# A change to a kernel

A Trainium2 kernel in raw Bass. Each change is traced through the code before it is run; then its result is given, and at the end why.

## The inputs

From the reference program:

~~~python
kernel_name = 'mk_flamingo_gated_d4_seqx_r8_8a6472'
~~~

The reference program's inputs, by name, type and shape:

~~~text
x: float32 [4, 512, 128]
ctx_1024: float32 [4, 77, 128]
mask_BxSxS2_bk0: bool [4, 512, 77]
mask_Bx1x1xS2_bf1: bool [4, 1, 1, 77]
g_xattn: float32 [4]
g_ffn: float32 [4]
L0_xattn_Wq: float32 [128, 128]
L0_xattn_bq: float32 [128]
L0_xattn_Wk: float32 [128, 128]
L0_xattn_bk: float32 [128]
L0_xattn_Wv: float32 [128, 128]
L0_xattn_bv: float32 [128]
L0_xattn_Wo: float32 [128, 128]
L0_xattn_bo: float32 [128]
L0_ffn_router_w: float32 [128, 8]
L0_ffn_router_b: float32 [8]
L0_ffn_expert_w: float32 [8, 128, 128]
L0_ffn_expert_b: float32 [8, 128]
L1_xattn_Wq: float32 [128, 128]
L1_xattn_Wk: float32 [128, 128]
L1_xattn_Wv: float32 [128, 128]
L1_xattn_gq: float32 [128]
L1_xattn_bq: float32 [128]
L1_xattn_gk: float32 [128]
L1_xattn_bk: float32 [128]
L1_xattn_gv: float32 [128]
L1_xattn_bv: float32 [128]
L1_ffn_gate_w: float32 [8, 128]
L1_ffn_wg: float32 [8, 512, 128]
L1_ffn_bg: float32 [8, 512]
L1_ffn_wi: float32 [8, 512, 128]
L1_ffn_bi: float32 [8, 512]
L1_ffn_wo: float32 [8, 128, 512]
L1_ffn_bo: float32 [8, 128]
L2_xattn_Wq: float32 [128, 1024]
L2_xattn_bq: float32 [1024]
L2_xattn_Wk: float32 [128, 1024]
L2_xattn_bk: float32 [1024]
L2_xattn_Wv: float32 [128, 1024]
L2_xattn_bv: float32 [1024]
L2_xattn_Wo: float32 [1024, 128]
L2_xattn_bo: float32 [128]
L2_ffn_g1: float32 [128]
L2_ffn_Wq: float32 [128, 128]
L2_ffn_Wdkv: float32 [128, 64]
L2_ffn_Wuk: float32 [64, 128]
L2_ffn_Wuv: float32 [64, 128]
L2_ffn_Wo: float32 [128, 128]
L2_ffn_g2: float32 [128]
L2_ffn_gate_w: float32 [128, 8]
L2_ffn_w1: float32 [8, 128, 256]
L2_ffn_w2: float32 [8, 256, 128]
L3_xattn_w_q: float32 [128, 128]
L3_xattn_b_q: float32 [128]
L3_xattn_w_k: float32 [128, 128]
L3_xattn_b_k: float32 [128]
L3_xattn_w_v: float32 [128, 128]
L3_xattn_b_v: float32 [128]
L3_xattn_w_o: float32 [128, 128]
L3_xattn_b_o: float32 [128]
L3_ffn_Wp1: float32 [128, 128]
L3_ffn_bp1: float32 [128]
L3_ffn_Wp2: float32 [128, 8]
L3_ffn_bp2: float32 [8]
L3_ffn_W1: float32 [8, 128, 256]
L3_ffn_b1: float32 [8, 256]
L3_ffn_W2: float32 [8, 256, 128]
L3_ffn_b2: float32 [8, 128]
L3_ffn_Wo: float32 [128, 128]
L3_ffn_bo: float32 [128]
~~~

## The kernel

This version passes the check below. Parts that the changes do not touch are left out, as marked.

~~~python
import numpy as np
import concourse.bass as bass
from concourse import mybir
from contextlib import ExitStack
F32 = mybir.dt.float32
BF16 = mybir.dt.bfloat16
F16 = mybir.dt.float16
U8 = mybir.dt.uint8
ALU = mybir.AluOpType
ACT = mybir.ActivationFunctionType
AX = mybir.AxisListType
B, S, D = 4, 512, 128
KEYS = 77
H, HD = 16, 8
HD2 = 64
P = 128
TB = S // P
NT = B * TB
HK = H * KEYS
CK = B * KEYS
NC = -(-HK // P)
# ... lines 22 to 35 left out
X0, F0, X1, F1, X2, MLA, MOE, X3, F3 = range(9)
KV1 = 2
ROUNDS = {X0: 1, F0: 1, X1: 2, F1: 1, X2: 1, MLA: 2, MOE: 1, X3: 1, F3: 1}
TURNED = {X0: 1, F0: 1, X1: 2, F1: 1, X2: 1, MLA: 1, MOE: 1, X3: 1, F3: 1}
# ... lines 40 to 43 left out
X_NEW = {X0: NT, F0: B + NT, X1: NT, F1: B + NT * E, X2: NT, MLA: B, MOE: NT * E, X3: B + NT, F3: B}
XNEW0 = {s: 2 + sum(X_NEW[i] for i in range(s)) for s in range(10)}
LAYER = {X0: 0, X1: 1, X2: 2, X3: 3}
KV_PS0 = {X0: 0, X1: 2, X2: 3, X3: 3 + H}
KV_SB0 = {X0: 0, X2: 2, X3: 2 + H}
FOLD = {X0: 0, X1: 1, X3: 2}
UNIT0 = {F1: 0, MOE: B * E * J1}
# ... lines 51 to 58 left out
def skewed_loop(eng, steps, total, unroll):
    deep = max(lag for _, lag in steps)
    turns = (total - deep) // unroll
    t = 0
    while t < total + deep:
        if t == deep and turns > 1:
            with eng.Fori(0, turns) as g:
                for i in range(unroll):
                    for f, lag in steps:
                        f(Tile(g, unroll, t + i - lag))
            t += turns * unroll
        else:
            for f, lag in steps:
                if 0 <= t - lag < total:
                    f(Tile(None, unroll, t - lag))
            t += 1
# ... lines 75 to 81 left out
GROUPS = {
    "a": [("ident", P), ("hm", H), ("desc", E), ("gates", 8), ("ctxT", CK),
          ("0wq", D), ("0wk", D), ("0wv", D), ("0wo", D), ("0b", 3), ("0bo", D)],
    "b": [("0we", E * D), ("0eb", D), ("0rw", E), ("0rb", E),
          ("1wq", D), ("1wkv", 2 * D), ("1gb", 6), ("1gw", E), ("1bo", D)],
    "c": [("2wqT", 8 * D), ("2wk", 8 * D), ("2wv", 8 * D), ("2wo", 8 * D), ("2b", 24), ("2bo", D), ("2cm", KEYS)],
    "d": [("mwq", D), ("mwd", LAT), ("mwuk", D), ("mwuv", D), ("mwo", D), ("mg", 2), ("mgw", E), ("mcm", P)],
    "e": [("3wq", D), ("3wk", D), ("3wv", D), ("3wo", D), ("3b", 3), ("3bo", D), ("rot", P),
# ... lines 90 to 101 left out
def build(nc, x_in, packed, w_ffn1, w_moe, w_ffn3, rope, mask1, mask3, out):
    ctx = ExitStack()
    with ctx:
# ... lines 105 to 109 left out
        def w(name, rows=P):
            a, n = PLACE[name]
            return W[0:rows, a:a + n]
        x = sb("x", [P, NT, D])
# ... lines 114 to 120 left out
        VW = sb("VW", [P, B, NC, D])
        VBD = sb("VBD", [P, HK])
        att = sb("att", [P, 4, HK])
        PT = sb("PT", [P, 2, NC, P])
        C = sb("C", [P, B * HK])
        U = sb("U", [P, 3 * E * HID1])
        mask_u8 = sb("mask_u8", [P, NT * KEYS], U8)
        mask3_u8 = sb("mask3_u8", [P, CK], U8)
# ... lines 129 to 133 left out
        stats = sb("stats", [P, NT, 6])
        mv = sb("mv", [P, NT, 2])
        ve = sb("ve", [P, NT])
        msq = sb("msq", [P, NT])
        rstd = sb("rstd", [P, NT])
# ... lines 139 to 144 left out
        o_sum = sb("o_sum", [P, TB, VE])
        w_all = sb("w_all", [P, NT, E])
        w_c = sb("w_c", [P, TB, E])
        G3 = sb("G3", [P, 6, B, E])
        hp_s = sb("hp_s", [P, B])
        m4 = sb("m4", [P, B, E])
        r_s = att[:, :, :].rearrange("p a n -> p (a n)")[:, 4096:4096 + S].rearrange("p (i d) -> p i d", d=D)
        att_flat = att[:, :, :].rearrange("p a n -> p (a n)")
        wT_s = att_flat[0:E, 2 * HK:2 * HK + B * S].rearrange("e (i p) -> e i p", p=P)
# ... lines 154 to 163 stand in the diff
        vT2 = att[:, 2:4, :].rearrange("p a n -> p (a n)").rearrange("p (c n) -> p c n", n=CK)
        VWT = U[:, 4096:4096 + B * HK].rearrange("p (b n) -> p b n", b=B)
        y = U[:, 9100:9100 + NT * D].rearrange("p (t d) -> p t d", d=D)
        cosT = U[:, 11264:11264 + S]
        sinT = U[:, 11264 + S:11264 + 2 * S]
        WG1 = U[:, 0:E * HID1].rearrange("p (e n) -> p e n", e=E)
        WI1 = U[:, E * HID1:2 * E * HID1].rearrange("p (e n) -> p e n", e=E)
        WO1 = U[:, 2 * E * HID1:3 * E * HID1].rearrange("p (e j d) -> p e j d", e=E, d=D)
        bgi = sb("bgi", [P, 2, E, J1])
        W1M = U[:, 0:E * HID2].rearrange("p (e n) -> p e n", e=E)
        W2M = U[:, E * HID2:2 * E * HID2].rearrange("p (e j d) -> p e j d", e=E, d=D)
        W3F = U[:, 4096:4096 + E * SEL].rearrange("p (e n) -> p e n", e=E)
        mneg = C[:, 0:NT * KEYS].rearrange("p (t k) -> p t k", k=KEYS)
        KT = C[:, 0:B * S]
        VP = KBD[:, :, :].rearrange("p b n -> p (b n)")[:, 0:NT * H * PIECES * VE // 2].bitcast(BF16)\
            .rearrange("p (t h c d) -> p t h c d", h=H, c=PIECES, d=VE)
# ... lines 180 to 186 stand in the diff
        o_s = C[:, B * S:2 * B * S].rearrange("p (t d) -> p t d", d=D)
        c_s = C[:, B * S:2 * B * S]
        R0 = 12 * NT * E
        sg = att_flat[:, R0:R0 + 2 * S].rearrange("p (a n) -> p a n", a=2)
        hh = att_flat[:, R0 + 2 * S:R0 + 4 * S].rearrange("p (a n) -> p a n", a=2)
        sel = att[:, 0:2, 0:SEL]
        wide = PT[:, :, 0:E, :]
        hsum = PT[:, :, E, :]
        ps = ctx.enter_context(nc.psum_tensor("ps", [P, 8, BANK], F32))
# ... lines 196 to 210 left out
        kbd, vbd, vw_ps, vw_sb, vw_bo = map(sem, ("kbd_done", "vbd_done", "vw_ps", "vw_sb", "vw_bo"))
# ... lines 212 to 225 left out
        h3_ps, h3_sb, r3_ps, r3_sb, o3_ps, fin = map(sem, ("h3_ps", "h3_sb", "r3_ps", "r3_sb", "o3_ps", "fin"))
        stored, scratch_w = sem("stored"), sem("w_staged")
        CREDITS = [(turned, 1), (turned_sb, 1), (vw_ps, 2), (vw_sb, 1), (e0_ps, 2), (e0_read, 2), (e0_summed, 2), (gated, 2), (down_ps, 2),
                   (m_expd, 4), (m_probsT, 3), (m_normed, 1), (m_summed, 1), (m_scores, 8), (m_probsT_ps, 6), (m_attn, 2),
                   (x_new, 2), (scores, 2), (scores_read, 1), (shifted, 1), (expd, 2), (probs, 2), (probsT_ps, 6),
                   (probsT, 3), (attn_out, 2)]
        def tiles_before(s):
            return LAYER[s] * NT
        def wait(eng, sm, value):
# ... lines 235 to 240 stand in the diff
            return bass.ds(b * TB + i, n)
        def cols(b, n=S):
            return bass.ds(b * n, n)
        def batch(t, b):
            v = t[:, bass.ds(b, 1)]
            return v.rearrange("p b n -> p (b n)") if len(v.shape) == 3 else v.rearrange("p b c n -> p (b c n)")
        def heads(a):
            return a.rearrange("p (h k) -> p h k", k=KEYS)
        def over_keys(a):
# ... lines 250 to 257 left out
        def starts(eng, s):
            if s > X0:
# ... lines 260 to 262 left out
        def _(sp):
# ... lines 264 to 279 left out
            sp.wait_ge(x_new, XNEW0[X2])
# ... lines 281 to 290 left out
        def _(pe):
            mm = pe.matmul
            ident = w("ident")
            pe.wait_ge(ld["a"], 16)
            def turn(nth, rounds, rows=P, s=None, b=0):
# ... lines 296 to 299 left out
                for i in range(TB):
                    t = pe.transpose(ps[:, bank, i * rows:(i + 1) * rows], xn_at[nth % 2][0:rows, i, :],
                                     ident[0:rows, 0:rows])
# ... lines 303 to 316 left out
            def route(s, b, weight):
                turned_copied(s, b)
                for i in range(TB):
                    t = mm(ps[:, 6, (b * TB + i) * E:(b * TB + i + 1) * E],
                           FT[:, (b * TB + i) * P:(b * TB + i + 1) * P], weight, start=True, stop=True)
                t.then_inc(router_ps, 1)
            def weighted_bias(n, rows):
                pe.wait_ge(w_ready, n + 1)
                for b in range(B):
                    for i in range(TB):
                        t = pe.transpose(ps[0:E, 2 + b, i * P:(i + 1) * P], w_all[:, b * TB + i, :], ident)
                    t.then_inc(wT_ps, 1)
                for b in range(B):
                    pe.wait_ge(wT_sb, n * B + b + 1)
                    for i in range(TB):
                        t = mm(ps[:, 2 + b, i * D:(i + 1) * D], wT_s[:, b * TB + i, :], rows, start=True, stop=True)
                    t.then_inc(wb_ps, 1)
            def fold_values(s, wo, b):
                n = FOLD[s] * B + b
                pe.wait_ge(vbd, n + 1)
# ... lines 337 to 343 stand in the diff
                starts(pe, s)
                if s in (X0, X3):
                    l = LAYER[s]
                    pe.wait_ge(ld["a" if s == X0 else "e"], 16)
                    mm(ps[:, 0, 0:CK], w(f"{l}wk"), w("ctxT"), start=True, stop=True).then_inc(kv_ps, 1)
                    mm(ps[:, 1, 0:CK], w(f"{l}wv"), w("ctxT"), start=True, stop=True).then_inc(kv_ps, 1)
                    pe.wait_ge(kv_sb, KV_SB0[s] + 2)
# ... lines 351 to 358 stand in the diff
                               w("ctxT")[:, b * KEYS:(b + 1) * KEYS], w("1wkv"), start=True, stop=True)
# ... lines 360 to 367 stand in the diff
                        if u >= 6:
                            pe.wait_ge(kv_sb, KV_SB0[X2] + u - 5)
                        wt = w("2wk") if u % 2 == 0 else w("2wv")
                        c = u // 2
                        mm(ps[:, u % 6, 0:CK], wt[:, c * D:(c + 1) * D], w("ctxT"), start=True, stop=True)\
                            .then_inc(kv_ps, 1)
                    pe.wait_ge(kv_sb, KV_SB0[X2] + H)
                    for u in range(3 * H):
# ... lines 376 to 380 left out
                        lhs = (w("2wqT")[rows, c * D:(c + 1) * D],
                               w("2b")[rows, c:c + 1].to_broadcast([HD2, P]),
                               w("2wo")[rows, c * D:(c + 1) * D])[k]
                        rhs = (kT2, kT2, vT2)[k][rows, c, :]
                        mm(ps[:, u % 6, 0:CK], lhs, rhs, start=True, stop=True).then_inc(fold_ps, 1)
                    pe.wait_ge(fold_act, 3 * H // 2)
                    pe.wait_ge(fold_dve, 3 * H // 2)
                    for b in range(B):
                        if b >= 2:
                            pe.wait_ge(fold_act, 3 * H // 2 + b - 1)
                        for c in range(NC):
                            m = P if c < NC - 1 else LAST
                            k = 3 * (b % 2) + c // 4
                            t = pe.transpose(ps[0:m, k, (c % 4) * D:(c % 4 + 1) * D], VWT[:, b, c * P:c * P + m],
                                             ident)
                        t.then_inc(fold_ps, 1)
            def cross(s):
                n0 = tiles_before(s)
                def score(t):
                    pe.wait_ge(staged, t.n + n0 + 1)
                    if s in (X1, X2):
                        pe.wait_ge(scores_read, t.n + (LAYER[s] - 1) * NT + 1)
                    else:
                        pe.wait_ge(shifted, t.n + n0 + 1)
                    causal = s == X2 and t.k % TB == 0
                    for c in range(3):
                        a, z = c * BANK, min((c + 1) * BANK, HK)
                        m = mm(flat[:, a:z], qs[:, t.slot(2), :], batch(KBD, t.group)[:, a:z],
                               start=True, stop=not (causal or s == X3))
                        if causal:
                            m = mm(flat[:, a:z], identb[:, :], cmaskb[:, a:z], start=False, stop=True)
                        if s == X3:
                            m = mm(flat[:, a:z], identb[:, :], batch(nb3, t.group)[:, a:z], start=False, stop=True)
# ... lines 414 to 419 stand in the diff
                            m = P if c < NC - 1 else LAST
# ... lines 421 to 427 stand in the diff
                        for c in range(4 * k, min(4 * k + 4, NC)):
                            m = P if c < NC - 1 else LAST
                            q = mm(ps[:, 6 + t.slot(2), 0:D], PT[0:m, t.slot(2), c, :],
                                   batch(VW, t.group)[0:m, c * D:(c + 1) * D], start=(c == 0), stop=(c == NC - 1))
                    q.then_inc(attn_out, 1)
                if s != X2:
# ... lines 434 to 446 stand in the diff
                bias = 1 if s == F1 else 0
                per = E * TB + bias
                x0 = XNEW0[s]
                pe.wait_ge(x_new, x0)
                def chunk(c):
                    def up(u):
                        e, j = divmod(u, J)
                        if s == F1:
# ... lines 455 to 457 left out
                        t = mm(ps[:, u % 2, :], wg[:, e, j * P:(j + 1) * P], FT[:, cols(c)], start=True, stop=True)
                        if wi is not None:
                            t = mm(ps[:, 2 + u % 2, :], wi[:, e, j * P:(j + 1) * P], FT[:, cols(c)],
                                   start=True, stop=True)
                        t.then_inc(up_ps, 1)
                    def down(u):
# ... lines 464 to 470 left out
                        for i in range(TB):
                            t = mm(ps[:, 4 + e % 2, i * D:(i + 1) * D], hh[:, u % 2, i * P:(i + 1) * P], wo[:, e, j, :],
# ... lines 473 to 475 left out
                    for u in range(1, units):
                        up(u)
                        if s == F1 and u == 1:
                            pe.wait_ge(scratch_w, c + 1)
                            for i in range(TB):
                                t = pe.transpose(ps[0:E, 6, i * P:(i + 1) * P], w_c[:, i, :], ident)
                            t.then_inc(wT_ps, 1)
                        down(u - 1)
                        if s == F1 and u == 2:
                            pe.wait_ge(wT_sb, c + B + 1)
                            for i in range(TB):
                                t = mm(ps[:, 7, i * D:(i + 1) * D], wT_c[:, i, :], w("1bo", E), start=True, stop=True)
                            t.then_inc(wb_ps, 1)
                    down(units - 1)
                with pe.Fori(0, B) as c:
                    chunk(c)
            keys_values(X0)
            def q0(b):
# ... lines 494 to 501 stand in the diff
            weighted_bias(0, w("0eb", E))
            def experts0(t):
                pe.wait_ge(e0_staged, t.n + 1)
                pe.wait_ge(e0_read, t.n + 1)
                for c in range(2):
                    m = mm(ps[:, 6 * t.slot(2) + c, :], qs[:, t.slot(2), :], w("0we")[:, c * BANK:(c + 1) * BANK],
                           start=True, stop=True)
                m.then_inc(e0_ps, 1)
            skewed_loop(pe, [(experts0, 0)], NT, TB)
            keys_values(X1)
            def q1(b):
                turned_copied(X1, b)
                for i in range(TB):
# ... lines 515 to 521 stand in the diff
            cross(X1)
            prepare(F1, lambda b: route(F1, b, w("1gw")))
            pe.wait_ge(ld["f1"], 16)
            experts(F1, J1, WG1, WI1, WO1)
            keys_values(X2)
            prepare(X2, None)
            cross(X2)
            pe.wait_ge(ld["d"], 16)
            def latents(b):
                turned_copied(MLA, b)
                mm(ps[:, 6, :], w("mwq"), xnT_s[:, :], start=True, stop=True).then_inc(mla_ps, 1)
                mm(ps[0:LAT, 5, :], w("mwd"), xnT_s[:, :], start=True, stop=True).then_inc(mla_ps, 1)
            prepare(MLA, latents)
            for b in range(B):
                pe.wait_ge(mla_sb, b * 2 + 2)
                for i in range(TB):
                    t = mm(ps[:, b, i * D:(i + 1) * D], c_s[0:LAT, b * S + i * P:b * S + (i + 1) * P], w("mwuv", LAT),
# ... lines 539 to 543 left out
                mm(ps[:, 4 + 2 * (b % 2), :], w("mwuk", LAT), c_s[0:LAT, b * S:(b + 1) * S], start=True, stop=True)\
# ... lines 545 to 549 left out
            def score(t):
# ... lines 551 to 553 left out
                for i in range(TB):
                    pe.wait_ge(m_expd, n * 4 + i + 1)
                    z = (i + 1) * P
                    mm(ps[:, i, i * P:z], identb[:, :], diagb[:, :], start=True, stop=False, skip_group_check=True)
                    mm(ps[:, i, 0:z], qh[:, t.slot(2), i * P:(i + 1) * P], KT[:, bass.ds(b * S, z)], start=False, stop=True,
                       skip_group_check=True).then_inc(m_scores, 1)
            def turn_probs(t):
                n = t.n
                for k in range(3):
                    pe.wait_ge(m_probsT, n * 3 + k + 1)
                    for c in range(4 * k, min(4 * k + 4, len(BLOCKS))):
# ... lines 565 to 567 left out
                        q = pe.transpose(ps[:, 4 + k, (c % 4) * P:(c % 4 + 1) * P],
                                         Pm[:, t.slot(2), i, j * P:(j + 1) * P], ident)
                    q.then_inc(m_probsT_ps, 1)
            def weigh(t):
# ... lines 572 to 574 left out
                for c, (i, j) in enumerate(BLOCKS):
                    if c % 4 == 0:
                        pe.wait_ge(m_probsT, n * 3 + c // 4 + 4)
                    for half in range(2):
                        q = mm(ps[:, 7, i * PIECES * VE:(i + 1) * PIECES * VE], PH[:, t.slot(2), half, c, :],
                               values_of(b, j, h), start=(j == 0 and half == 0), stop=(j == i and half == 1))
                q.then_inc(m_attn, 1)
            skewed_loop(pe, [(score, 0), (turn_probs, 1), (weigh, 2)], B * H, 2)
            pe.wait_ge(m_normed, B * H + 1)
            for b in range(B):
                for i in range(TB):
                    t = pe.transpose(ps[:, b, i * P:(i + 1) * P], o_s[:, b * TB + i, :], ident)
                t.then_inc(ot_ps, 1)
            for b in range(B):
                pe.wait_ge(ot_sb, b + 1)
                for i in range(TB):
                    t = mm(ps[:, 4 + b, i * D:(i + 1) * D], oT_s[b % 2][:, i * P:(i + 1) * P], w("mwo"),
                           start=True, stop=True)
                t.then_inc(yo_ps, 1)
            prepare(MOE, lambda b: route(MOE, b, w("mgw")))
            pe.wait_ge(ld["moe"], 16)
            experts(MOE, J2, W1M, None, W2M)
            keys_values(X3)
            def q3(b):
                turned_copied(X3, b)
                mm(ps[:, 6, :], w("3wq"), xnT_s[:, :], start=True, stop=True).then_inc(q_ps, 1)
                pe.wait_ge(q_sb, b + B + 1)
                if b >= 3:
# ... lines 603 to 610 stand in the diff
            mm(ps[:, 6, 0:B], w("wp1"), FT[:, S - 1:B * S:S], start=True, stop=True).then_inc(pol, 1)
            pe.wait_ge(pol_sb, 1)
            for b in range(B):
                t = mm(ps[:, 7, b * E:(b + 1) * E], hp_s[:, b:b + 1].to_broadcast([P, P]), w("wp2"),
                       start=True, stop=True)
            t.then_inc(pol, 1)
            def ffn3(t):
                sl = t.slot(2)
                pe.wait_ge(sel_done, t.n + 1)
                for f in range(J2):
                    mm(ps[:, f, :], sel[:, sl, f * P:(f + 1) * P], FT[:, cols(t.n)], start=True, stop=True)\
                        .then_inc(h3_ps, 1)
                for f in range(J2):
                    pe.wait_ge(h3_sb, t.n * J2 + f + 1)
                    a = HID2 + J2 + f * D
                    m = mm(ps[:, 2, :], sel[:, sl, a:a + D], hh[:, f, :], start=(f == 0), stop=(f == J2 - 1))
# ... lines 627 to 629 left out
                for i in range(TB):
                    m = mm(ps[:, 3, i * D:(i + 1) * D], r_s[:, i, :], w("3fwo"), start=True, stop=True)
                m.then_inc(o3_ps, 1)
            skewed_loop(pe, [(ffn3, 0)], B, 2)
        @block.scalar
        def _(act):
# ... lines 636 to 638 left out
            def turned_copy(s, b, k, copies):
                act.wait_ge(turned, TURN0[s] + k * B + b + 2)
                for dst, scale, bias in copies:
                    if bias is not None:
                        t = go(dst, ps[:, turn_bank(s, b), :], ACT.Identity, scale=scale, bias=bias)
                    elif scale is not None:
                        t = go(dst, ps[:, turn_bank(s, b), :], ACT.Copy, scale=scale)
                    else:
                        t = go(dst, ps[:, turn_bank(s, b), :], ACT.Copy)
                t.then_inc(turned_sb, 1)
            def copy_vw(b, k0):
                vw = VW[:, b, :, :].rearrange("p c n -> p (c n)")
                go(vw[:, 0:4 * D], ps[:, k0, :], ACT.Copy)
                go(vw[:, 4 * D:8 * D], ps[:, k0 + 1, :], ACT.Copy)
                go(vw[:, 8 * D:9 * D], ps[:, k0 + 2, 0:D], ACT.Copy)
                return go(vw[0:LAST, 9 * D:10 * D], ps[0:LAST, k0 + 2, D:2 * D], ACT.Copy)
# ... lines 655 to 661 stand in the diff
                    b_ = w(f"{LAYER[s]}b")
                    act.wait_ge(ld["a" if s == X0 else "e"], 16)
                    act.wait_ge(kv_ps, KV_PS0[s] + 1)
# ... lines 665 to 672 stand in the diff
                    for r, dst in enumerate((kT_s, vT_s)):
# ... lines 674 to 681 stand in the diff
                        c = u // 2
                        act.wait_ge(kv_ps, KV_PS0[X2] + u + 1)
                        k = 8 if u % 2 == 0 else 16
                        go((kT2 if u % 2 == 0 else vT2)[:, c, :], ps[:, u % 6, 0:CK], ACT.Identity,
                           bias=w("2b")[:, k + c:k + c + 1]).then_inc(kv_sb, 1)
                    for u in range(0, 3 * H, 2):
                        act.wait_ge(fold_ps, u + 1)
                        go(folded(u), ps[:, u % 6, 0:CK].rearrange("p (b k) -> p b k", k=KEYS), ACT.Copy)\
                            .then_inc(fold_act, 1)
                    for b in range(B):
                        act.wait_ge(fold_ps, 3 * H + b + 1)
                        copy_vw(b, 3 * (b % 2)).then_inc(fold_act, 1)
            def cross(s, scale):
                n0 = tiles_before(s)
                def stage(t):
                    act.wait_ge(scores, t.n + n0 + 1)
                    go(qs[:, t.slot(2), :], FT[:, bass.ds(t.n * P, P)], ACT.Copy).then_inc(staged, 1)
                def exponent(t):
                    act.wait_ge(shifted, t.n + n0 + 2)
                    act.wait_ge(probsT_ps, t.n * 3 + 3 * n0 + 3)
                    go(att[:, 2 + t.slot(2), :], att[:, t.slot(2), :], ACT.Exp, scale=scale).then_inc(expd, 1)
                def evacuate(t):
                    act.wait_ge(attn_out, t.n + n0 + 1)
                    for k in range(3):
                        act.wait_ge(probsT_ps, t.n * 3 + 3 * n0 + k + 7)
                        if k < 2:
                            go(PT[:, t.slot(2), 4 * k:4 * k + 4, :].rearrange("p c n -> p (c n)"), ps[:, 3 + k, :],
                               ACT.Copy).then_inc(probsT, 1)
# ... lines 710 to 716 stand in the diff
            def copy_wT(n):
                for b in range(B):
                    act.wait_ge(wT_ps, n * B + b + 1)
                    go(wT_s[:, b * TB:(b + 1) * TB, :].rearrange("e i p -> e (i p)"), ps[0:E, 2 + b, :], ACT.Copy)\
                        .then_inc(wT_sb, 1)
            def hidden(s, J, dst):
                units = E * J
                u0 = UNIT0[s]
                with act.Fori(0, B) as c:
# ... lines 726 to 730 left out
                        act.wait_ge(up_ps, c * units + u0 + u + 1)
                        if s == F1:
                            act.wait_ge(gated, c * units + u0 + u + 1)
                            go(dst[:, u % 2, :], ps[:, u % 2, :], ACT.Silu, bias=bgi[:, 0, e, j:j + 1]).then_inc(silu, 1)
                        else:
                            act.wait_ge(down_ps, c * units + u0 + u + 1)
                            go(dst[:, u % 2, :], ps[:, u % 2, :], ACT.Silu).then_inc(silu, 1)
            keys_values(X0)
            for b in range(B):
# ... lines 740 to 747 stand in the diff
            for b in range(B):
                turned_copy(F0, b, 0, [(FT[:, cols(b)], None, None)])
            gate_exp(0, 3, G[:, 1, :, :], G[:, 2, :, :])
            copy_wT(0)
            def stage0(t):
                act.wait_ge(e0_ps, t.n + 1)
                go(qs[:, t.slot(2), :], FT[:, bass.ds(t.n * P, P)], ACT.Copy).then_inc(e0_staged, 1)
            act.wait_ge(turned_sb, TURN0[F0] + B + 1)
            skewed_loop(act, [(stage0, 0)], NT, TB)
# ... lines 757 to 763 stand in the diff
            act.wait_ge(turned_sb, TURN0[X1] + 2 * B + 1)
            cross(X1, 1.0)
            starts(act, F1)
            for b in range(B):
                turned_copy(F1, b, 0, [(FT[:, cols(b)], None, None)])
            gate_exp(1, TOP1 + 12, G[:, 10, :, 0:1], G[:, 11, :, 0:1])
            act.wait_ge(ld["bgi"], 16)
            hidden(F1, J1, sg)
            keys_values(X2)
            for b in range(B):
                turned_copy(X2, b, 0, [(FT[:, cols(b)], None, None)])
            act.wait_ge(turned_sb, TURN0[X2] + B + 1)
            cross(X2, HD2 ** -0.5)
# ... lines 777 to 809 left out
            skewed_loop(act, [(first_exponents, 0), (high_half, 1), (last_exponent, 0)], B * H, 2)
# ... lines 811 to 814 left out
                go(oT_s[b % 2][:, :], ps[:, b, :], ACT.Copy).then_inc(ot_sb, 1)
            starts(act, MOE)
            for b in range(B):
                turned_copy(MOE, b, 0, [(FT[:, cols(b)], w("mg")[:, 1:2], None)])
            gate_exp(2, TOP1 + TOP2 + 12, G[:, 10, :, 0:1], G[:, 11, :, 0:1])
            hidden(MOE, J2, hh)
            keys_values(X3)
            for b in range(B):
# ... lines 823 to 830 stand in the diff
            for b in range(B):
                turned_copy(F3, b, 0, [(FT[:, cols(b)], None, None)])
            act.wait_ge(pol, 1)
            go(hp_s[:, :], ps[:, 6, 0:B], ACT.Gelu, bias=w("bp1")).then_inc(pol_sb, 1)
            def gelu3(t):
                sl = t.slot(2)
                wait(act, r3_ps, t.n)
                for f in range(J2):
# ... lines 839 to 844 left out
            skewed_loop(act, [(gelu3, 0)], B, 2)
        @block.gpsimd
        def _(pool):
# ... lines 848 to 854 left out
            def roots(s, k=0):
                for b in range(B):
                    root(ROUND0[s] + k * B + b, b)
            def block_values(s, b):
                pool.wait_ge(vw_ps, b + FOLD[s] * B + 1)
                tt(heads(VBD_at[b % 2]), vT_s[:, b * KEYS:(b + 1) * KEYS].unsqueeze(1).to_broadcast([P, H, KEYS]),
                   over_keys(w("hm")), ALU.mult).then_inc(vbd, 1)
            def values_and_roots(s):
                starts(pool, s)
                if s == X1:
                    for r in range(KV1):
                        root(ROUND0[X1] - KV1 + r, r)
# ... lines 867 to 876 stand in the diff
                def normalize(t):
                    pool.wait_ge(recip, t.n + n0 + 1)
                    p = heads(att[:, 2 + t.slot(2), :])
                    tt(p, p, over_keys(ri[:, t.slot(2), :]), ALU.mult).then_inc(probs, 1)
                skewed_loop(pool, [(normalize, 0)], NT, TB)
            pool.wait_ge(ld["a"], 16)
            values_and_roots(X0)
            cross(X0)
            pool.wait_ge(ld["m1"], 16)
            pool.tensor_scalar(C[:, 0:NT * KEYS], mask_u8[:, :], 1.0e9, -1.0e9, ALU.mult, ALU.add).then_inc(mneg_set, 1)
            roots(F0)
            values_and_roots(X1)
            roots(X1, 1)
            cross(X1)
            roots(F1)
            roots(X2)
            cross(X2)
# ... lines 894 to 896 left out
            roots(MLA)
            roots(MLA, 1)
            pool.wait_ge(mla_sb, 3 * B)
            pool.wait_ge(v_split, B)
            def head_queries(t):
                b, h = batch_and_head(t)
                pool.wait_ge(m_scores, t.n * 4 + 4)
                tt(qh[:, t.slot(2), :], FT[:, cols(b)], w("hm")[:, bass.ds(h, 1)].to_broadcast([P, S]), ALU.mult)\
# ... lines 905 to 917 stand in the diff
        @block.vector
        def _(dve):
            v = nc.vector
            tt, ts, stt = v.tensor_tensor, v.tensor_scalar, v.scalar_tensor_tensor
            def moments(n, src, b, rms=None, rows=P):
                for i in range(TB):
                    v.bn_stats(stats[0:rows, b * TB + i, :], src(i)).then_inc(s_stats, 1)
                dve.wait_ge(s_stats, TB * (n + 1))
# ... lines 926 to 963 left out
            def block_keys(s):
                starts(dve, s)
                dst = KBD[:, :, :].rearrange("p b (h k) -> p b h k", k=KEYS)
                if s == X1:
                    dve.wait_ge(turned_sb, TURN0[X1])
                elif s == X0:
                    dve.wait_ge(kv_sb, 1)
                for b in range(B):
# ... lines 972 to 978 stand in the diff
                    dve.wait_ge(vw_sb, (FOLD[s] + 1) * B + 1)
                tt(VW[:, :, 0, :], VW[:, :, 0, :], w(f"{LAYER[s]}bo").unsqueeze(1).to_broadcast([P, B, D]), ALU.add)\
                    .then_inc(vw_bo, 1)
            def cross(s):
                n0 = tiles_before(s)
                def shift(t):
                    a = heads(att[:, t.slot(2), :])
                    dve.wait_ge(scores, t.n + n0 + 3)
# ... lines 987 to 991 left out
                    if s == X2:
                        tt(att[:, t.slot(2), :], flat[:, 0:HK], batch(C[:, :].rearrange("p (b n) -> p b n", b=B), t.group), ALU.add)\
                            .then_inc(scores_read, 1)
                    if s in (X1, X2):
                        src = a
                        dve.wait_ge(scores_read, t.n + (LAYER[s] - 1) * NT + 2)
# ... lines 998 to 1000 left out
                def total(t):
                    dve.wait_ge(expd, t.n + n0 + 3)
                    v.tensor_reduce(rs[:, t.slot(2), :], heads(att[:, 2 + t.slot(2), :]), AX.X, ALU.add)\
                        .then_inc(rowsum, 1)
                    dve.wait_ge(rowsum, t.n + n0 + 1)
                    dve.wait_ge(probs, t.n + n0 + 1)
                    v.reciprocal(ri[:, t.slot(2), :], rs[:, t.slot(2), :]).then_inc(recip, 1)
                def update(t):
                    dve.wait_ge(attn_out, t.n + n0 + 3)
# ... lines 1010 to 1016 stand in the diff
                one = lambda k: G[:, 3, :, k:k + 1]
                wide_ = lambda a: a.to_broadcast([P, NT, E])
                desc = w("desc").unsqueeze(1).to_broadcast([P, NT, E])
                lg = ps[:, 6, 0:NT * E].rearrange("p (i e) -> p i e", e=E)
                dve.wait_ge(router_ps, (n + 1) * B)
                def first_largest(src, k, m, m2):
                    c.link(v.tensor_reduce(one(m), src, AX.X, ALU.max))
                    c.link(tt(g(k), src, wide_(one(m)), ALU.subtract))
# ... lines 1025 to 1028 left out
                if s == F0:
                    c.link(tt(g(0), lg, w("0rb").unsqueeze(1).to_broadcast([P, NT, E]), ALU.add))
# ... lines 1031 to 1068 left out
            def experts(s, J, acc):
# ... lines 1070 to 1075 left out
                dve.wait_ge(w_ready, 3 if s == MOE else 2)
# ... lines 1077 to 1098 left out
                    for e in range(E):
                        for j in range(J):
                            if s == F1:
                                gate_unit(e * J + j)
                            if j == 0 and e > 0:
                                add_expert(e - 1)
                    add_expert(E - 1)
            dve.wait_ge(ld["a"], 16)
            v.tensor_copy(identb[:, :], w("ident")).then_inc(bf_done, 1)
# ... lines 1108 to 1114 stand in the diff
            dve.wait_ge(ld["b"], 16)
            norm_x(F0)
            gate(F0, 0, 0, tg[:, 4:5])
            add_weighted_bias(0)
            def weigh_experts(t):
                dve.wait_ge(e0_ps, t.n + 3)
                dve.wait_ge(e0_summed, t.n + 1)
                ys = flat[:, 6 * BANK * t.slot(2):(6 * t.slot(2) + 2) * BANK].rearrange("p (e d) -> p e d", d=D)
                wt = w_all[:, bass.ds(t.n, 1), :].rearrange("p t e -> p (t e)").unsqueeze(2).to_broadcast([P, E, D])
# ... lines 1124 to 1134 left out
            skewed_loop(dve, [(weigh_experts, 0), (sum_experts, 1), (add_experts, 2)], NT, TB)
# ... lines 1136 to 1158 left out
            starts(dve, X2)
            for b in range(B):
                moments(ROUND0[X2] + b, rows_of(x, b), b)
            dve.wait_ge(ld["c"], 16)
            for u in range(1, 3 * H, 2):
                dve.wait_ge(fold_ps, u + 1)
                v.tensor_copy(folded(u), ps[:, u % 6, 0:CK].rearrange("p (b k) -> p b k", k=KEYS)).then_inc(fold_dve, 1)
            dve.wait_ge(ld["d"], 16)
            v.tensor_copy(heads(cmaskb[:, :]), w("2cm").unsqueeze(1).to_broadcast([P, H, KEYS])).then_inc(bf_done, 1)
# ... lines 1168 to 1174 stand in the diff
            n0 = ROUND0[MLA]
            for b in range(B):
                moments(n0 + b, rows_of(x, b), b)
            for b in range(B):
                normed(n0 + b, None, rows_of(x, b), rows_of(y, b), b)
            dve.wait_ge(s_xn, TB * (n0 + B))
            norm_y(MLA, n0 + B, 0)
            c = Chain(dve, v_chain)
# ... lines 1183 to 1217 left out
            skewed_loop(dve, [(divide, 3), (maxima, 0), (low_half, 1)], B * H, 2)
# ... lines 1219 to 1222 left out
            starts(dve, MOE)
            norm_y(MOE, ROUND0[MOE], B)
            gate(MOE, 2, TOP1 + TOP2, None)
            experts(MOE, J2, y)
            starts(dve, X3)
# ... lines 1228 to 1230 left out
            dve.wait_ge(kv_ps, KV_PS0[X3] + 3)
# ... lines 1232 to 1236 left out
            c.link(tt(perb(kB_s), perb(ps[:, 2, 0:CK]), table(sinT), ALU.mult))
# ... lines 1238 to 1240 left out
                xb, yb = x[:, tok(b, 0, TB), :], y[:, tok(b, 0, TB), :]
                stt(xb, yb, tg[:, 6:7], xb, ALU.mult, ALU.add).then_inc(x_new, 1)
            dve.wait_ge(x_new, XNEW0[X3] + B)
            norm_x(X3)
            block_keys(X3)
            c = Chain(dve, rope_chain)
            for b in range(B):
                dve.wait_ge(rot_ps, b + 1)
                c.link(tt(rope_a, FT[:, cols(b)], cosT, ALU.mult))
# ... lines 1250 to 1256 stand in the diff
            dve.wait_ge(y_set, 1)
            for b in range(B):
                moments(ROUND0[F3] + b, rows_of(x, b), b)
            for b in range(B):
                dve.wait_ge(y_set, max(b, 1))
                nth = TURN0[F3] + b
                normed(ROUND0[F3] + b, nth, rows_of(x, b), xn_of(nth), b)
                dve.wait_ge(s_xn, TB * (ROUND0[F3] + b + 1))
                tt(y[:, b * TB:(b + 1) * TB, :], xn_at[nth % 2][:, :, :],
# ... lines 1266 to 1297 left out
            skewed_loop(dve, [(select, 0), (finish, 1)], B, 2)
# ... lines 1299 to 1308 left out
def _pack(i):
    f = np.float32
    ident = np.eye(P, dtype=f)
# ... lines 1312 to 1318 left out
    v = {
        "ident": ident,
# ... lines 1321 to 1323 left out
        "ctxT": i["ctx_1024"].reshape(CK, D).T,
        "0wq": i["L0_xattn_Wq"].T, "0wk": i["L0_xattn_Wk"].T, "0wv": i["L0_xattn_Wv"].T, "0wo": i["L0_xattn_Wo"].T,
# ... lines 1326 to 1332 left out
        "2wqT": two(i["L2_xattn_Wq"].T), "2wk": i["L2_xattn_Wk"], "2wv": i["L2_xattn_Wv"], "2wo": two(i["L2_xattn_Wo"]),
# ... lines 1334 to 1338 left out
        "3wq": i["L3_xattn_w_q"], "3wk": i["L3_xattn_w_k"], "3wv": i["L3_xattn_w_v"], "3wo": i["L3_xattn_w_o"],
# ... lines 1340 to 1354 left out
def kernel(**inputs):
# ... lines 1356 to 1366 left out
    arrays = {
# ... lines 1368 to 1377 left out
        "mask3": np.ascontiguousarray(np.broadcast_to(i["mask_Bx1x1xS2_bf1"].reshape(1, CK), (P, CK))).view(np.uint8),
# ... lines 1379 to 1388 left out
~~~

## The check

Each version is built for the chip and then run in the instruction-level simulator with its race detector on. The run must end, and the outputs must be finite and agree with the reference within bounds. A version can fail by a data race, a semaphore race, a deadlock, NaN or inf, wrong values, a read of memory that it has not written, or a refusal by the build. The simulator fills memory that was never written with NaN and refuses most reads of bytes that still belong to an earlier tile. The race detector takes semaphore waits and drains, with what follows from them, as order. Queue order serves between TensorE's matmuls and transposes, except in the row-tile case below; on another engine it does not order a compute instruction's write after an earlier compute instruction's read, whatever the distance. It also counts as data races, when nothing orders them, two engines on one PSUM bank and 32-partition quadrant, reads included; two matmuls from different row tiles of one tiling mode into one bank and quadrant; and two Pool instructions in which different Q7 cores both read or both write the same 16 partitions, the cores being counted from each operand's start partition. A wait on an engine's compute instruction covers its earlier compute instructions. Most reads of SBUF or PSUM bytes last written under another tensor's name are refused, padding included.

## Change 1, to the kernel above

~~~diff
--- before.py
+++ after.py
@@ -154,10 +154,10 @@
         wT_c = PT[0:E, 0, 0:TB, :]
         G = att[:, :, :].rearrange("p a n -> p (a n)")[:, 0:12 * NT * E].rearrange("p (k t e) -> p k t e", k=12, e=E)
         xn_at = (xn_s, PT[:, 1, 4:8, :])
-        VBD_at = (VBD[:, :], att[:, 2, :])
+        VBD_at = (VBD[:, :], att[:, 3, :])
         mask3_f = att[:, 1, 0:CK]
         kT_s = att[:, 0, 0:CK]
-        vT_s = att[:, 0, CK:2 * CK]
+        vT_s = PT[:, 0, 0:4, :].rearrange("p c n -> p (c n)")[:, 0:CK]
         kA_s = att[:, 0, 2 * CK:3 * CK]
         kB_s = att[:, 0, 3 * CK:4 * CK]
         kT2 = att[:, 0:2, :].rearrange("p a n -> p (a n)").rearrange("p (c n) -> p c n", n=CK)
@@ -180,7 +180,7 @@
         v_rest = VBD[:, 0:S]
         PH = PT[:, :, :, :].rearrange("p a c n -> p (a c n)").bitcast(F16)\
             .rearrange("p (a l c n) -> p a l c n", a=2, l=2, n=P)
-        rope_a, rope_b = PT[:, 0, 0:4, :].rearrange("p c n -> p (c n)"), PT[:, 1, 0:4, :].rearrange("p c n -> p (c n)")
+        rope_a, rope_b = PT[:, 0, 4:8, :].rearrange("p c n -> p (c n)"), PT[:, 1, 0:4, :].rearrange("p c n -> p (c n)")
         nb3 = C[:, 0:B * HK // 2].bitcast(BF16).rearrange("p (b n) -> p b n", b=B)
         qh = VBD[:, 0:2 * S].rearrange("p (a n) -> p a n", a=2)
         Pm = att[:, :, :].rearrange("p a n -> p (a n)")[:, 0:2 * TB * S].rearrange("p (a i n) -> p a i n", a=2, i=TB)
@@ -235,6 +235,8 @@
             if isinstance(value, int) and value <= 0:
                 return
             eng.wait_ge(sm, value)
+        def fold_bank(s, b):
+            return 3 if s in (X0, X3) and b >= 2 else 0
         def turn_bank(s, b):
             return 5 if s in (X0, F0, F1, MOE) and b % 2 == 1 else 7
         def tok(b, i, n=1):
@@ -337,7 +339,7 @@
                 pe.wait_ge(vw_sb, n + 1)
                 for c in range(NC):
                     m = P if c < NC - 1 else LAST
-                    t = mm(ps[0:m, c // 4, (c % 4) * D:(c % 4 + 1) * D], VBD_at[b % 2][:, c * P:c * P + m], wo,
+                    t = mm(ps[0:m, fold_bank(s, b) + c // 4, (c % 4) * D:(c % 4 + 1) * D], VBD_at[b % 2][:, c * P:c * P + m], wo,
                            start=True, stop=True)
                 t.then_inc(vw_ps, 1)
             def keys_values(s):
@@ -351,8 +353,7 @@
                     if s == X3:
                         mm(ps[:, 2, 0:CK], w("rot"), kT_s, start=True, stop=True).then_inc(kv_ps, 1)
                         pe.wait_ge(kv_chain, 3)
-                    for b in range(2):
-                        fold_values(s, w(f"{l}wo"), b)
+                    fold_values(s, w(f"{l}wo"), 0)
                 elif s == X1:
                     for b in range(B):
                         t = mm(ps[0:KEYS, b // 2, (b % 2) * 2 * D:(b % 2 + 1) * 2 * D],
@@ -360,8 +361,7 @@
                     t.then_inc(kv_ps, 1)
                     for r in range(KV1):
                         turn(TURN0[X1] - KV1 + r, ROUND0[X1] - KV1 + r + 1, rows=KEYS)
-                    for b in range(2):
-                        fold_values(s, ident, b)
+                    fold_values(s, ident, 0)
                 else:
                     pe.wait_ge(ld["c"], 16)
                     for u in range(H):
@@ -414,6 +414,8 @@
                     m.then_inc(scores, 1)
                 def turn_probs(t):
                     pe.wait_ge(probs, t.n + n0 + 3)
+                    if isinstance(t.n, int) and t.n == 0 and s in (X0, X3):
+                        pe.wait_ge(vw_sb, (FOLD[s] + 1) * B + 1)
                     for k in range(3):
                         pe.wait_ge(probsT, t.n * 3 + 3 * n0 + k + 1)
                         for c in range(4 * k, min(4 * k + 4, NC)):
@@ -421,7 +423,12 @@
                             q = pe.transpose(ps[0:m, 3 + k, (c % 4) * P:(c % 4 + 1) * P],
                                              att[:, 2 + t.slot(2), c * P:c * P + m], ident)
                         q.then_inc(probsT_ps, 1)
+                def late_fold(t):
+                    if s in (X0, X3) and isinstance(t.n, int) and t.n + 2 < B:
+                        fold_values(s, w(f"{LAYER[s]}wo"), t.n + 2)
                 def product(t):
+                    if isinstance(t.n, int) and t.n == 0 and s in (X0, X3):
+                        pe.wait_ge(vw_bo, {X0: 1, X3: 3}[s])
                     pe.wait_ge(x_new, t.n + XNEW0[s] + (B if s == X3 else 0) - 1)
                     for k in range(3):
                         pe.wait_ge(probsT, t.n * 3 + 3 * n0 + k + 4)
@@ -434,13 +441,15 @@
                     pe.wait_ge(kbd, FOLD[s] + 1)
                 if s == X1:
                     pe.wait_ge(vw_sb, (FOLD[s] + 1) * B + 1)
+                elif s == X2:
+                    pe.wait_ge(vw_bo, 2)
                 else:
-                    pe.wait_ge(vw_bo, {X0: 1, X2: 2, X3: 3}[s])
+                    pe.wait_ge(vw_sb, FOLD[s] * B + 3)
                 if s == X2:
                     pe.wait_ge(bf_done, 3)
                 if s == X3:
                     pe.wait_ge(nb_set, 1)
-                skewed_loop(pe, [(score, 0), (product, 3), (turn_probs, 2)], NT, TB)
+                skewed_loop(pe, [(score, 0), (late_fold, 0), (product, 3), (turn_probs, 2)], NT, TB)
             def experts(s, J, wg, wi, wo):
                 units = E * J
                 u0 = UNIT0[s]
@@ -494,8 +503,7 @@
                 turned_copied(X0, b)
                 mm(ps[:, 6, :], w("0wq"), xnT_s[:, :], start=True, stop=True).then_inc(q_ps, 1)
             prepare(X0, q0)
-            for b in range(2, B):
-                fold_values(X0, w("0wo"), b)
+            fold_values(X0, w("0wo"), 1)
             cross(X0)
             pe.wait_ge(ld["b"], 16)
             prepare(F0, lambda b: route(F0, b, w("0rw")))
@@ -515,7 +523,7 @@
                     t = mm(ps[:, 3 + b, i * D:(i + 1) * D], xnT_s[:, i * P:(i + 1) * P], w("1wq"), start=True, stop=True)
                 t.then_inc(q_ps, 1)
             prepare(X1, q1)
-            for b in range(2, B):
+            for b in range(1, B):
                 fold_values(X1, ident, b)
             for b in range(B):
                 turn(TURN0[X1] + B + b, ROUND0[X1] + B + b + 1)
@@ -603,8 +611,7 @@
                     pe.wait_ge(roped, b - 2)
                 mm(ps[:, 3 + b % 3, :], w("rot"), FT[:, b * S:(b + 1) * S], start=True, stop=True).then_inc(rot_ps, 1)
             prepare(X3, q3)
-            for b in range(2, B):
-                fold_values(X3, w("3wo"), b)
+            fold_values(X3, w("3wo"), 1)
             cross(X3)
             prepare(F3, None)
             pe.wait_ge(turned_sb, TURN0[F3] + B + 1)
@@ -655,7 +662,7 @@
             def fold_values(s, b):
                 n = b + FOLD[s] * B
                 act.wait_ge(vw_ps, n + 3)
-                copy_vw(b, 0).then_inc(vw_sb, 1)
+                copy_vw(b, fold_bank(s, b)).then_inc(vw_sb, 1)
             def keys_values(s):
                 starts(act, s)
                 if s in (X0, X3):
@@ -665,8 +672,7 @@
                     go(kT_s, ps[:, 0, 0:CK], ACT.Identity, bias=b_[:, 1:2]).then_inc(kv_sb, 1)
                     act.wait_ge(kv_ps, KV_PS0[s] + 2)
                     go(vT_s, ps[:, 1, 0:CK], ACT.Identity, bias=b_[:, 2:3]).then_inc(kv_sb, 1)
-                    for b in range(2):
-                        fold_values(s, b)
+                    fold_values(s, 0)
                 elif s == X1:
                     act.wait_ge(ld["b"], 16)
                     gb = w("1gb")
@@ -674,8 +680,7 @@
                         act.wait_ge(turned, TURN0[X1] - KV1 + r + 2)
                         go(dst, ps[:, 7, 0:CK], ACT.Identity, scale=gb[:, 2 + 2 * r:3 + 2 * r],
                            bias=gb[:, 3 + 2 * r:4 + 2 * r]).then_inc(turned_sb, 1)
-                    for b in range(2):
-                        fold_values(s, b)
+                    fold_values(s, 0)
                 else:
                     act.wait_ge(ld["c"], 16)
                     for u in range(H):
@@ -710,7 +715,10 @@
                         else:
                             go(PT[:, t.slot(2), 8, :], ps[:, 5, 0:P], ACT.Copy)
                             go(PT[0:LAST, t.slot(2), 9, :], ps[0:LAST, 5, P:2 * P], ACT.Copy).then_inc(probsT, 1)
-                skewed_loop(act, [(stage, 0), (evacuate, 3), (exponent, 1)], NT, TB)
+                def late_fold(t):
+                    if s in (X0, X3) and isinstance(t.n, int) and t.n + 2 < B:
+                        fold_values(s, t.n + 2)
+                skewed_loop(act, [(stage, 0), (evacuate, 3), (exponent, 1), (late_fold, 0)], NT, TB)
             def gate_exp(n, chain, src, dst):
                 act.wait_ge(gate_chain, chain)
                 go(dst, src, ACT.Exp).then_inc(exp_gate, 1)
@@ -740,8 +748,7 @@
                 turned_copy(X0, b, 0, [(xnT_s[:, :], None, None)])
                 act.wait_ge(q_ps, b + 1)
                 go(FT[:, cols(b)], ps[:, 6, :], ACT.Identity, bias=w("0b")[:, 0:1]).then_inc(q_sb, 1)
-            for b in range(2, B):
-                fold_values(X0, b)
+            fold_values(X0, 1)
             act.wait_ge(q_sb, B)
             cross(X0, HD ** -0.5)
             starts(act, F0)
@@ -757,7 +764,7 @@
             keys_values(X1)
             for b in range(B):
                 turned_copy(X1, b, 0, [(xnT_s[:, :], None, None)])
-            for b in range(2, B):
+            for b in range(1, B):
                 fold_values(X1, b)
             for b in range(B):
                 turned_copy(X1, b, 1, [(FT[:, cols(b)], w("1gb")[:, 0:1], w("1gb")[:, 1:2])])
@@ -823,8 +830,7 @@
                 turned_copy(X3, b, 0, [(xnT_s[:, :], None, None)])
                 act.wait_ge(q_ps, b + 2 * B + 1)
                 go(FT[:, cols(b)], ps[:, 6, :], ACT.Identity, bias=w("3b")[:, 0:1]).then_inc(q_sb, 1)
-            for b in range(2, B):
-                fold_values(X3, b)
+            fold_values(X3, 1)
             act.wait_ge(roped, B)
             cross(X3, HD ** -0.5)
             starts(act, F3)
@@ -867,10 +873,9 @@
                     pool.wait_ge(turned_sb, TURN0[X1] + 1)
                 else:
                     pool.wait_ge(kv_sb, KV_SB0[s] + 2)
-                for b in range(2):
-                    block_values(s, b)
+                block_values(s, 0)
                 roots(s)
-                for b in range(2, B):
+                for b in range(1, B):
                     block_values(s, b)
             def cross(s):
                 n0 = tiles_before(s)
@@ -905,13 +910,13 @@
                     .then_inc(head_q, 1)
             skewed_loop(pool, [(head_queries, 0)], B * H, 2)
             starts(pool, MOE)
+            roots(MOE)
             pool.wait_ge(ld["m3"], 16)
             for b in range(B):
                 t = pool.tensor_scalar(heads(nb3[:, b, :]),
                                        mask3_u8[:, b * KEYS:(b + 1) * KEYS].unsqueeze(1).to_broadcast([P, H, KEYS]),
                                        -NEG, NEG, ALU.mult, ALU.add)
             t.then_inc(nb_set, 1)
-            roots(MOE)
             values_and_roots(X3)
             cross(X3)
             roots(F3)
@@ -972,7 +977,7 @@
                     t = tt(dst[:, b], kT_s[:, b * KEYS:(b + 1) * KEYS].unsqueeze(1).to_broadcast([P, H, KEYS]),
                            over_keys(w("hm")), ALU.mult)
                 t.then_inc(kbd, 1)
-            def add_output_bias(s, n):
+            def add_output_bias(s):
                 if s == X2:
                     dve.wait_ge(fold_act, 3 * H // 2 + B)
                 else:
@@ -1010,7 +1015,10 @@
                     xt = x[:, bass.ds(t.n, 1), :].rearrange("p t d -> p (t d)")
                     stt(xt, ps[:, 6 + t.slot(2), 0:D], tg[:, LAYER[s]:LAYER[s] + 1], xt, ALU.mult, ALU.add)\
                         .then_inc(x_new, 1)
-                skewed_loop(dve, [(shift, 0), (total, 1), (update, 3)], NT, TB)
+                def late_bias(t):
+                    if s in (X0, X3) and isinstance(t.n, int) and t.n == 1:
+                        add_output_bias(s)
+                skewed_loop(dve, [(shift, 0), (total, 1), (late_bias, 1), (update, 3)], NT, TB)
             def gate(s, n, base, tanh):
                 c = Chain(dve, gate_chain, base)
                 g = lambda k: G[:, k, :, :]
@@ -1108,7 +1116,6 @@
             dve.wait_ge(ld["x"], 16)
             norm_x(X0)
             block_keys(X0)
-            add_output_bias(X0, 1)
             dve.wait_ge(tanh_done, 1)
             cross(X0)
             starts(dve, F0)
@@ -1168,7 +1175,7 @@
             v.tensor_copy(diagb[:, :], w("mcm")).then_inc(bf_done, 1)
             for b in range(B):
                 normed(ROUND0[X2] + b, TURN0[X2] + b, rows_of(x, b), xn_of(TURN0[X2] + b), b)
-            add_output_bias(X2, 2)
+            add_output_bias(X2)
             dve.wait_ge(fold_dve, 3 * H // 2)
             cross(X2)
             starts(dve, MLA)
@@ -1250,7 +1257,6 @@
                 c.link(tt(rope_b, ps[:, 3 + b % 3, :], sinT, ALU.mult))
                 tt(FT[:, cols(b)], rope_a, rope_b, ALU.add).then_inc(roped, 1)
                 dve.wait_ge(roped, b + 1)
-            add_output_bias(X3, 3)
             cross(X3)
             starts(dve, F3)
             ts(bo3[:, :], w("3fbo"), 0.3, None, ALU.mult).then_inc(y_set, 1)
~~~

### Trace

1. The hunks, in order.
 - `VBD_at[1]` moves from `att[:, 2, :]` to `att[:, 3, :]`.
 - `vT_s` moves from `att[:, 0, CK:2*CK]` to the first 308 columns of `PT[:, 0, 0:4]`.
 - `rope_a` moves to `PT[:, 0, 4:8]`.
 - `fold_bank` is new: banks 3 to 5 for X0/X3 with b >= 2, otherwise 0 to 2.
 - PE: `keys_values` folds batch 0 only. X0/X3 fold 1 before `cross`, and 2 and 3 in `late_fold` (t.n = 0, 1). X1 folds 1 to 3 after `prepare`.
 - PE `cross`: entry waits `vw_sb >= FOLD*B+3`; `turn_probs` tile 0 waits `vw_sb >= (FOLD+1)*B+1`; `product` tile 0 waits `vw_bo`.
 - ACT folds are moved to match, with `late_fold` last in each trip.
 - Pool: `block_values` 0, then `roots`, then 1 to 3; `roots(MOE)` moves ahead of the `nb3` writes.
 - DVE: `add_output_bias` loses n and becomes `late_bias` for X0/X3.

2. Semaphore offsets. `CREDITS` gives `vw_ps` 2, `vw_sb` 1, `probs` 2, `probsT` 3, `probsT_ps` 6, `shifted` 1, `expd` 2 and `scores` 2. For X0, PE fold b waits `vbd >= b+1` and `vw_sb >= b+1`, so fold b needs b copies done. ACT fold b waits `vw_ps >= b+3`, which is fold b done. Pool `block_values(b)` waits `vw_ps >= b+1`, which is fold b-2 done and frees `VBD_at[b%2]`. The entry wait of 3 means two copies (b = 0, 1); the `turn_probs` wait of 5 means all four.

3. Does `skewed_loop` reach the late calls with an integer t.n? The deepest lag is 3 and t = 0, 1, 2 run in the prologue, so late_fold at t = 0, 1 has `Tile(None, unroll, 0)` and `Tile(None, unroll, 1)`. `late_bias` at lag 1 with t.n == 1 falls at t = 2. PE's `turn_probs` tile 0 falls at t = 2. PE's `product` tile 0 is at t = 3, inside the Fori if `turns > 1`: total is 16, deep 3, and the unroll is TB = 4, so turns = 13 // 4 = 3 and the loop begins at t == 3. There the call is `Tile(g, unroll, 3 + 0 - 3)`. The Tile class is left out; its `.n` with a register g would be an expression g*4+0, not an int. `t.n == 0` is then never an int test that succeeds, so `pe.wait_ge(vw_bo, ...)` may not be issued in `product`.

4. What does that missing wait cost? `product` tile 0 reads `VW[:, 0, 0]`, which `add_output_bias` writes on DVE at t = 2. Is there another order? DVE trip t=2 runs shift(2), total(1), late_bias(1). Product tile 0 on PE waits `x_new`, `probsT >= 0+k+4` and follows PE's own order: PE t=2 has score(2), turn_probs(0); t=3 has score(3), product(0). Score(3) waits `shifted >= t.n+n0+1 = 4`; with credit 1 this is three shifts done, so shift(2) on DVE. A wait on an engine's compute instruction covers its earlier compute instructions, but shift(2) precedes late_bias. `x_new >= t.n + XNEW0 - 1` is 1, met at the start by the credit. `probsT` comes from ACT evacuate(0), which waits `attn_out` and `probsT_ps`. At ACT t=3 the order is stage(3), evacuate(0), exponent(2). stage(3) waits `scores >= 4`, meaning score(1). Before that, exponent(1) at t=2 waits `shifted >= 3`, shift(1). None of these follows late_bias.

5. Is that lazy premise right, namely that t.n in the first Fori turn is non-integer? The code itself treats t.n as possibly non-integer: `wait` tests `isinstance(value, int)`, and late_fold tests `isinstance(t.n, int)`. `Tile(g, unroll, ...)` against `Tile(None, ...)` shows the distinction, and the Fori body is emitted once. An integer n there would be wrong for later turns. Q: could it still be harmless? Only if it resolves to the integer 0, and the printed uses give no sign of that.

6. X0 with numbers: `add_output_bias` waits `vw_sb >= 5` and adds `0bo` into `VW[:, :, 0, :]`, then increments `vw_bo`. Product tile 0 reads `batch(VW, 0)[0:m, 0:D]`, the same bytes. The earlier entry wait on `vw_bo` was replaced by `vw_sb >= FOLD*B+3`, and `turn_probs` tile 0 waits only `vw_sb >= 5`, an ACT semaphore. `probs >= 3` leads back to normalize(0), `recp`-style `recip >= 1` and DVE total(0) at t = 1, which precedes late_bias. So the DVE write and the PE read are unordered. X3 repeats it.

7. Remaining places: correction on naming first, the semaphore in step 6 is `recip`. `VBD_at[1]` in `att[:, 3]`: block_values(3) writes it, fold 3 reads it, and exponent(1) overwrites it at ACT t = 2, after ACT late_fold(1) waited `vw_ps >= 6`. Closed; that wait also covers fold 3's read.

8. Fold banks 3 to 5 against `turn_probs`: tile 0 waits `vw_sb >= 5`, after ACT's copies of banks 3 to 5. Against X3's `rot` banks 3 to 5, read by DVE: late_fold(0) follows score(0), which waits `staged`, and ACT stages only after `act.wait_ge(roped, B)`. No conflict there.

9. `vT_s` in `PT[:, 0, 0:4]` against evacuate(0), which writes `PT[:, 0]` at t = 3: it needs `probsT_ps` from turn_probs(0), behind `vw_sb >= 5` and so behind fold 3 and `vbd >= 4`. `rope_a` uses columns 4:8, disjoint from `vT_s`. The handover from earlier users of PT rests on `starts`, whose body is left out.

10. Deadlock? PE fold 2 needs `vbd >= 3` (Pool, after fold 0) and `vw_sb >= 3`; ACT fold 2 needs `vw_ps >= 5`; fold 3 needs `vbd >= 4`, which Pool gives after fold 1. DVE late_bias at t = 2 needs `vw_sb >= 5`, given by ACT at t = 1, and shift(2), total(1) before it need score(2) and expd of tile 1, exponent(1) at ACT t = 2. No cycle appears. `roots(MOE)` moved ahead of `nb3` only reorders Pool; its waits are left out.

11. Weighing: the certain fault is the bias add against product tile 0, because the only wait on `vw_bo` for X0 and X3 sits under an integer test in a step first traced inside the Fori at t = 3. Values may even come out right, since the add is likely early, but the detector goes by order. The doubt is the unseen Tile class. A data race on `VW` is expected, met first in layer X0.

Verdict before the run: it fails with a data race (chance of passing: 14 in 100).

### Result

The version failed with a data race.

~~~text
RaceCondition: Single-core race (core 0)
WRITE(VW) without proper synchronization with prior op READ(VW) which is PE instruction #85, but this WRITE is only synchronized with PE instructions through #71.
Prior Instruction I-267 :  PE Matmult out=[dt.float32@ps_set+3072:[[4096, 128], [1, 128]]] in=[dt.float32@VW_set:R[PE_tmp_265][[5120, 128], [1, 128]], dt.float32@PT_set:[[2560, 128], [1, 128]]] start_tensor_calc=True stop_tensor_calc=False tile_size=(128, 128) tile_position=(0, 0) 
Current Instruction I-5914 : DVE TensorTensor wait:S[vw_sb]>=5 out=[dt.float32@VW_set:[[5120, 128], [1280, 4], [1, 128]]] in=[dt.float32@VW_set:[[5120, 128], [1280, 4], [1, 128]], dt.float32@W_set+983:[[9016, 128], [0, 4], [1, 128]]] op=AluOpType.add  update:S[vw_bo]++1
~~~

## Trying a fix

Step 6, with step 3's loop count, found it: I-5914 is `late_bias(1)`, whose `VW` write waits only `vw_sb >= 5`; I-267, PE #85, is product tile 0 in bank 6 (offset 3072). The integer test dropped its `vw_bo` wait; `turn_probs` tile 0 can carry it.

~~~diff
--- before.py
+++ after.py
@@ -417,4 +417,5 @@
                     if isinstance(t.n, int) and t.n == 0 and s in (X0, X3):
                         pe.wait_ge(vw_sb, (FOLD[s] + 1) * B + 1)
+                        pe.wait_ge(vw_bo, {X0: 1, X3: 3}[s])
                     for k in range(3):
                         pe.wait_ge(probsT, t.n * 3 + 3 * n0 + k + 1)
@@ -428,6 +429,4 @@
                         fold_values(s, w(f"{LAYER[s]}wo"), t.n + 2)
                 def product(t):
-                    if isinstance(t.n, int) and t.n == 0 and s in (X0, X3):
-                        pe.wait_ge(vw_bo, {X0: 1, X3: 3}[s])
                     pe.wait_ge(x_new, t.n + XNEW0[s] + (B if s == X3 else 0) - 1)
                     for k in range(3):
~~~

`turn_probs` tile 0 is issued at t = 2 before the Fori, so its `vw_bo` wait is emitted for X0 and X3 and orders the bias add before every product. DVE reaches `late_bias` after `shift(2)` and `total(1)`, which need `score(2)` and `exponent(1)`, not this turn, so no deadlock is expected. The remaining risk is a race hidden behind the first, likely in the moved `vT_s` or X3 buffers, where `starts` is left out. Chance of passing: 83 in 100.

The patched version passed the check.

The run confirms that order is restored in X0 and X3; the patched version was not run on a chip. The patch cures the fault. The transposes of probability tile 0 now wait for the bias add too, which only `product` needs. Dropping the test on the tile number in `product` would, by the code, also mend it, with a constant wait in each turn; that was not run. Bank 6 alone leaves tile 2 possible, but the message's counts name the tile. The printed PE matmuls and transposes up to the end of `score(2)` are 2 for keys and values, 20 in `prepare`, 40 in the four folds and 9 in three scores, which is 71. Then `turn_probs` tile 0 adds 10 and `score(3)` adds 3, so #85 is the first matmul of product tile 0.

## Why change 1 failed

The deciding rule is from the Trainium skill: engines run in parallel and are ordered only through semaphores, so a write on DVE and a read on PE need a wait that is really emitted. Before the change the `vw_bo` wait stood at the entry of `cross`, outside any loop and under no tile test. A chip could therefore multiply with unbiased `VW` too; this was not tried on a chip.

The trace in hindsight. The forecast was right. Step 3 decided it; steps 4 and 6 found no other order.

One loose phrase reads as false if taken alone. Step 6: "`turn_probs` tile 0 waits only `vw_sb >= 5`"; it also waits `probs` >= 3, which the next sentence of the step follows, and `probsT` >= 1, 2, 3, which the credit of 3 meets. None of them follows the add.

Step 3 rested on the left-out Tile class, and step 5's doubt is settled by the register offset `R[PE_tmp_265]` in the message. Steps 9 and 10 lean on the left-out `starts` and root bodies. The X3 repeat in step 6 was not shown by the failing run, as the message is about the wait `vw_sb` >= 5 of X0; the patched version moves that wait as well.

To carry over. When a one-time wait is guarded by an integer test on the tile number in a software-pipelined loop, compute at which trip that tile is traced: a step whose lag equals the deepest lag has its tile 0 inside the runtime loop, if one is emitted, and there the guard drops the wait.
